# A change to a kernel

A Trainium2 kernel in raw Bass. Each change is traced through the code before it is run; then its result is given, and at the end why.

## The inputs

From the reference program:

~~~python
kernel_name = 'mk_conv_seq_d2_conv_nchw96_d1e003'
~~~

The reference program's inputs, by name, type and shape:

~~~text
x: float32 [16, 96, 64, 64]
L0_conv_fc1_w: float32 [96, 96]
L0_conv_fc1_b: float32 [96]
L0_conv_fc1_s: float32 [96]
L0_conv_fc1_t: float32 [96]
L0_conv_ew: float32 [192, 192]
L0_conv_eb: float32 [192]
L0_conv_es: float32 [192]
L0_conv_et: float32 [192]
L0_conv_fc2_w: float32 [96, 192]
L0_conv_fc2_b: float32 [96]
L0_conv_fc2_s: float32 [96]
L0_conv_fc2_t: float32 [96]
L1_conv_w1: float32 [576, 96]
L1_conv_g1: float32 [576]
L1_conv_b1: float32 [576]
L1_conv_m1: float32 [576]
L1_conv_v1: float32 [576]
L1_conv_wd: float32 [576, 1, 3, 3]
L1_conv_gd: float32 [576]
L1_conv_bd: float32 [576]
L1_conv_md: float32 [576]
L1_conv_vd: float32 [576]
L1_conv_w2: float32 [96, 576]
L1_conv_g2: float32 [96]
L1_conv_b2: float32 [96]
L1_conv_m2: float32 [96]
L1_conv_v2: float32 [96]
~~~

## The kernel

This version passes the check below.

~~~python
import concourse.bass as bass
from concourse import mybir
from contextlib import ExitStack
B, C, H, W = 16, 96, 64, 64
WS = 8
NODES = WS * WS
O = 2 * C
KN = 8
HID = 576
FULL, HALF = HID // 128, HID % 128
PAIRS = (H // WS) * (W // WS) // 2
CHUNKS = H // WS
PPC = PAIRS // CHUNKS
CW = WS * W
STRIP = 16
STRIPS = H // STRIP
SLOTS = PAIRS // STRIPS
TAPS = 9
PADW = W + 2
ONE128 = 128
NPAIRS, NSTRIPS = B * PAIRS, B * STRIPS
def valid(v, n):
    return not isinstance(v, int) or 0 <= v < n
def misc_jobs(b, p):
    t, i = p // SLOTS, p % SLOTS
    jobs = []
    half = p // 16
    bi = b + half
    c0 = 4 if half == 0 else 0
    q = p % 16
    if valid(bi, B):
        if 1 <= q <= 4:
            jobs.append(("fc1", bi, c0 + q - 1))
        if 2 <= q <= 5:
            jobs.append(("ssq", bi, c0 + q - 2))
        if 9 <= q <= 12:
            jobs.append(("inv", bi, c0 + q - 9))
    if p % 4 == 1:
        bc, c = (b, (p - 5) // 4) if p >= 5 else (b - 1, CHUNKS - 1)
        if valid(bc, B):
            jobs.append(("fc2", bc, c))
    s = STRIPS * b + t - 2
    if valid(s, NSTRIPS) and i <= FULL:
        jobs += [("w1", s, i, m) for m in range(3 if i < FULL else 2)]
    if valid(s - 1, NSTRIPS) and i >= 4:
        jobs.append(("w2", s - 1, i - 4))
    return jobs
def jobs_in(b, upto=PAIRS):
    return sum(len(misc_jobs(b, p)) for p in range(16 if b < 0 else 0, upto))
PER_IMAGE = jobs_in(1)
BEFORE = {-1: 0, 0: jobs_in(-1)}
BEFORE[1] = BEFORE[0] + jobs_in(0)
for _b in range(2, B):
    BEFORE[_b] = BEFORE[1] + (_b - 1) * PER_IMAGE
BEFORE[B] = BEFORE[B - 1] + jobs_in(B - 1)
def jobs_before(b):
    return BEFORE[b] if isinstance(b, int) else BEFORE[1] + (b - 1) * PER_IMAGE
def job_at(b, p, kind, which):
    n = 0
    for pp in range(16 if isinstance(b, int) and b < 0 else 0, PAIRS):
        for j in misc_jobs(b, pp):
            n += 1
            if pp == p and j[0] == kind and j[-1] == which and (kind != "w1" or j[2] == p % SLOTS):
                return jobs_before(b) + n
    raise AssertionError((b, p, kind, which))
def bank_of(b, p, k):
    if not isinstance(b, int):
        b = 1
    return (jobs_before(b) + jobs_in(b, p) + k) % 2
def when(b, p, ago):
    p -= ago
    return (b, p) if p >= 0 else (b - 1, p + PAIRS)
def taps_of(i):
    first = [(g, k) for k in range(1, TAPS) for g in (0, 1)]
    second = [(g, k) for k in range(1, TAPS) for g in (2, 3, 4)]
    mine = {2: first[0:5], 3: first[5:10], 4: first[10:16],
            5: second[0:5], 6: second[5:10], 7: second[10:15]}.get(i, [])
    previous = {0: second[15:20], 1: second[20:24]}.get(i, [])
    return mine, previous
def tap_number(s, g, k):
    k -= 1
    return s * 5 * (TAPS - 1) + (2 * k + g if g < 2 else 2 * (TAPS - 1) + 3 * k + g - 2) + 1
def due(count):
    return not isinstance(count, int) or count > 0
def build(nc, x, p97, p128, rows97, consts, consts128, consts16, out):
    f32, f16, u32 = mybir.dt.float32, mybir.dt.float16, mybir.dt.uint32
    ALU, ACT, AX = mybir.AluOpType, mybir.ActivationFunctionType, mybir.AxisListType
    ctx = ExitStack()
    with ctx:
        def sb(name, shape, dt=f32):
            return ctx.enter_context(nc.sbuf_tensor(name, shape, dt))
        def pb(name, shape):
            return ctx.enter_context(nc.psum_tensor(name, shape, f32))
        def sem(name):
            return ctx.enter_context(nc.semaphore(name))
        w97 = sb("w97", [C + 1, P97])
        w128 = sb("w128", [128, P128])
        cst = sb("cst", [128, CF])
        ones = sb("ones", [C, 1])
        onesq = sb("onesq", [128, 4 * PPC, C + 1])
        eye128 = sb("eye128", [128, 128])
        c16 = sb("c16", [128, C16], f16)
        wVU = sb("wVU", [C + 1, 2, O])
        l0sc = sb("l0sc", [C, 2])
        bn = sb("bn", [128, 3, 5])
        sc1, sh1 = sb("sc1", [128, 5]), sb("sh1", [128, 5])
        scd, shd = sb("scd", [128, 5]), sb("shd", [128, 5])
        sc2 = sb("sc2", [C, 2])
        tmp2 = sb("tmp2", [C, 2])
        zrow = sb("zrow", [128, W])
        expo = sb("expo", [128, 1])
        def col97(k):
            return w97[0:C, k:k + 1]
        fc1T = w97[0:C, 0:C]
        w1T = w97[0:C, C:C + HID]
        V97 = C + HID
        fc2T = w128[:, 0:3 * C].rearrange("p (k c) -> p k c", k=3)
        w2T = w128[:, 3 * C:8 * C].rearrange("p (g c) -> p g c", g=5)
        wd = w128[:, 8 * C:8 * C + 45].rearrange("p (g k) -> p g k", g=5)
        bnp = w128[:, 8 * C + 45:8 * C + 85].rearrange("p (n g) -> p n g", n=8)
        o_ = 8 * C + 85
        fc2s_row, g2_row, v2_row = (w128[:, o_ + k * C:o_ + (k + 1) * C] for k in range(3))
        nbias = cst[:, 0:1]
        maskw = cst[:, 1:17].rearrange("p (win k) -> p win k", win=2)
        onerow = cst[C:C + 1, 17:17 + NODES]
        eye = cst[:, 81:81 + NODES]
        I2 = c16[:, 0:NODES]
        Imask = c16[0:64, 64:128]
        negI = c16[0:64, 192:256]
        LK = c16[0:32, 256:256 + KN * 128].rearrange("p (k m) -> p k m", k=KN)
        xin = sb("xin", [C, 2, 4 * CW])
        xres = sb("xres", [C, 4, CW])
        y = sb("y", [C + 1, CHUNKS, CW])
        xn = sb("xn", [C + 1, CHUNKS, CW])
        ysq = sb("ysq", [C, 2, CW])
        ssq = sb("ssq", [128, 4 * PPC])
        clamped = sb("clamped", [128, 4 * PPC])
        inv = sb("inv", [128, 4 * PPC])
        sqn = sb("sqn", [128, 4 * PPC])
        diag = sb("diag", [128, 2, PPC, 128])
        invb = sb("invb", [C + 1, 2, CW])
        top8 = sb("top8", [128, 2, 8])
        idx = sb("idx", [128, 2, 8], u32)
        feat = sb("feat", [128, 2, 2, 2 * KN], f16)
        featT = sb("featT", [32, 2, NODES], f16)
        VU = sb("VU", [128, 2, 2, O])
        MV = sb("MV", [128, 2, 2, KN + 1, NODES])
        g = sb("g", [128, 2, 3, KN + 1, NODES])
        gflat = g[:, 0].rearrange("p c k n -> p (c k n)")
        c16f = gflat[:, 0:C16]
        r97 = g[0:C + 1, 1].rearrange("p c k n -> p (c k n)")[:, 0:3 * O]
        hid = sb("hid", [128, 2, PPC, 3, NODES])
        x1 = sb("x1", [C, H, W])
        hpad = sb("hpad", [128, 5, STRIP + 2, PADW])
        acc = sb("acc", [128, 2, 5, STRIP * W])
        res = sb("res", [C, 2, CW])
        pmisc = [pb(f"pmisc{k}", [128, 512]) for k in range(2)]
        pscore = pb("pscore", [128, 512])
        pself = pb("pself", [128, 512])
        pone = pb("pone", [128, KN, NODES])
        pvu = pb("pvu", [128, 512])
        pg = [pb(f"pg{k}", [128, 512]) for k in range(2)]
        param_load, consts_ready, bn_sqrt_in, bn_sqrt_out = (sem(n) for n in (
            "param_load", "consts_ready", "bn_sqrt_in", "bn_sqrt_out"))
        dve_setup, act_setup = sem("dve_setup"), sem("act_setup")
        xin_load = [sem(f"xin_load{k}") for k in range(2)]
        xres_load = [sem(f"xres_load{k}") for k in range(4)]
        store_done = [sem(f"store_done{k}") for k in range(2)]
        misc_ready, misc_evac = sem("misc_ready"), sem("misc_evac")
        ysq_ready, pool_step, inv_ready, diag_ready, xn_ready = (sem(n) for n in (
            "ysq_ready", "pool_step", "inv_ready", "diag_ready", "xn_ready"))
        score_ready, top8_ready, idx_ready, a_ready, feat_ready = (sem(n) for n in (
            "score_ready", "top8_ready", "idx_ready", "a_ready", "feat_ready"))
        featT_ready, featT_evac, onehot_in, onehot_ready = (sem(n) for n in (
            "featT_ready", "featT_evac", "onehot_in", "onehot_ready"))
        vu_ready, vu_evac, gather_ready, self_ready, gelu_done, self_gelu = (sem(n) for n in (
            "vu_ready", "vu_evac", "gather_ready", "self_ready", "gelu_done", "self_gelu"))
        sp_passed, pool_passed, dve_passed = sem("sp_passed"), sem("pool_passed"), sem("dve_passed")
        hid_ready, tap0_done, tap_done, relu_done = (sem(n) for n in (
            "hid_ready", "tap0_done", "tap_done", "relu_done"))
        block = ctx.enter_context(nc.Block())
        def image_loop(eng, image, tail):
            image(-1, 16, PAIRS)
            image(0, 0, PAIRS)
            with eng.Fori(1, B - 1) as b:
                image(b, 0, PAIRS)
            image(B - 1, 0, PAIRS)
            image(B, 0, tail)
        @block.sync
        def _(sp):
            sp.dma_start(w97[:, :], p97).then_inc(param_load, 16)
            sp.dma_start(w128[:, :], p128).then_inc(param_load, 16)
            sp.dma_start(r97[:, :], rows97).then_inc(param_load, 16)
            sp.dma_start(cst[:, :], consts).then_inc(param_load, 16)
            sp.dma_start(eye128[:, :], consts128).then_inc(param_load, 16)
            sp.dma_start(c16f[:, :], consts16).then_inc(param_load, 16)
            xv = x.rearrange("b c row col -> b c (row col)")
            ov = out.rearrange("b c row col -> b c (row col)")
            def load_half(b, h):
                sp.dma_start(xin[:, h, :], xv[b, :, h * 4 * CW:(h + 1) * 4 * CW]).then_inc(xin_load[h], 16)
            def load_res(b, c):
                sp.dma_start(xres[:, c % 4, :], xv[b, :, c * CW:(c + 1) * CW]).then_inc(xres_load[c % 4], 16)
            load_half(0, 0)
            load_half(0, 1)
            def image(b, p0, p1):
                for p in range(p0, p1):
                    t, i = p // SLOTS, p % SLOTS
                    if p in (1, 6) and valid(b, B) and valid(b + 1, B):
                        h = p // 6
                        if due(count := CHUNKS * b + 4 * h + 4):
                            sp.wait_ge(ysq_ready, count)
                        sp.sem_inc(sp_passed, 1)
                        load_half(b + 1, h)
                    if isinstance(b, int) and b == -1 and p >= 28:
                        load_res(0, p - 28)
                    if p % 4 == 2:
                        bc, c = (b, (p - 6) // 4) if p >= 6 else (b - 1, CHUNKS - 1)
                        bl, cl = (bc, c + 4) if c < 4 else (bc + 1, c - 4)
                        if valid(bc, B) and valid(bl, B):
                            fb, fp = when(b, p, 1)
                            sp.wait_ge(misc_evac, job_at(fb, fp, "fc2", c))
                            sp.sem_inc(sp_passed, 1)
                            load_res(bl, cl)
                    for s, cc, at in ((STRIPS * b + t - 3, 0, 6), (STRIPS * b + t - 4, 1, 0)):
                        if i == at and valid(s, NSTRIPS):
                            fb, fp = when(b, p, 1)
                            sp.wait_ge(misc_evac, job_at(fb, fp, "w2", 2 * cc + 1))
                            sp.sem_inc(sp_passed, 1)
                            tt = (t - 3 if cc == 0 else t - 4) % STRIPS
                            bb = b - 1 if (t - 3 - cc) < 0 else b
                            c = 2 * tt + cc
                            sp.dma_start(ov[bb, :, c * CW:(c + 1) * CW], res[:, cc, :]).then_inc(store_done[cc], 16)
            image_loop(sp, image, TAIL)
            for k in range(2):
                sp.wait_ge(store_done[k], 16 * NSTRIPS)
        @block.gpsimd
        def _(pool):
            pool.wait_ge(consts_ready, 1)
            def inverse_norms(b, p, bi, h):
                n = 2 * bi + h
                fb, fp = when(b, p, 2)
                if due(count := job_at(fb, fp, "ssq", 4 * h + 3)):
                    pool.wait_ge(misc_evac, count)
                if due(count := 4 * n):
                    pool.wait_ge(diag_ready, count)
                pool.sem_inc(pool_passed, 1)
                nc.gpsimd.tensor_scalar(clamped[:, :], ssq[:, :], 1e-24, None, ALU.max).then_inc(pool_step, 1)
                pool.wait_ge(pool_step, 3 * n + 1)
                nc.gpsimd.tensor_tensor(inv[:, :], clamped[:, :], expo[:, 0:1].to_broadcast([128, 4 * PPC]),
                                        ALU.pow).then_inc(pool_step, 1)
                pool.wait_ge(pool_step, 3 * n + 2)
                nc.gpsimd.tensor_tensor(sqn[:, :], ssq[:, :], inv[:, :], ALU.mult).then_inc(pool_step, 1)
                pool.wait_ge(pool_step, 3 * n + 3)
                if due(count := 4 * n):
                    pool.wait_ge(xn_ready, count)
                pool.sem_inc(pool_passed, 1)
                nc.gpsimd.tensor_scalar(onesq[:, :, C], sqn[:, :], -0.5, None, ALU.mult).then_inc(inv_ready, 1)
            def image(b, p0, p1):
                for p in range(p0, p1):
                    if p % 16 == 7:
                        h = 1 if p == 7 else 0
                        bi = b if h else b + 1
                        if valid(bi, B):
                            inverse_norms(b, p, bi, h)
            image_loop(pool, image, TAIL)
        @block.tensor
        def _(pe):
            def shared_job(b, p, k, job):
                n = jobs_before(b) + jobs_in(b if isinstance(b, int) else 1, p) + k
                if due(count := n - 1):
                    pe.wait_ge(misc_evac, count)
                ps = pmisc[bank_of(b, p, k)]
                kind = job[0]
                if kind == "fc1":
                    bi, c = job[1:]
                    if c % 4 == 0:
                        if due(count := 16 * (bi + 1)):
                            pe.wait_ge(xin_load[c // 4], count)
                    last = nc.tensor.matmul(ps[0:C, :], fc1T, xin[:, c // 4, (c % 4) * CW:(c % 4 + 1) * CW],
                                            start=True, stop=True)
                elif kind == "ssq":
                    bi, c = job[1:]
                    if due(count := CHUNKS * bi + c + 1):
                        pe.wait_ge(ysq_ready, count)
                    for j in range(PPC):
                        last = nc.tensor.matmul(ps[:, j:j + 1], ysq[:, c % 2, j * 128:(j + 1) * 128], ones[:, :],
                                                start=True, stop=True)
                elif kind == "inv":
                    bi, c = job[1:]
                    if due(count := CHUNKS * bi + c + 1):
                        pe.wait_ge(diag_ready, count)
                    for j in range(PPC):
                        last = nc.tensor.matmul(ps[0:C + 1, j * 128:(j + 1) * 128], onesq[:, (c % 4) * PPC + j, :],
                                                diag[:, c % 2, j, :], start=True, stop=True)
                elif kind == "fc2":
                    bc, c = job[1:]
                    if due(count := PAIRS * bc + PPC * (c + 1)):
                        pe.wait_ge(hid_ready, count)
                    hc = hid[:, c % 2]
                    pw = ps[0:C, :].rearrange("p (q win n) -> p q win n", q=PPC, win=2)
                    for w in range(2):
                        nc.tensor.matmul(pw[:, :, w, :], fc2T[:, 1 + w, :], hc[:, :, 2, :], start=(w == 0),
                                         stop=False)
                    nc.tensor.matmul(ps[0:C, :].rearrange("p (q n) -> p q n", q=PPC), fc2T[:, 0, :],
                                     hc[:, :, 0:2, :].rearrange("p q win n -> p q (win n)"), start=False, stop=False)
                    pe.wait_ge(xres_load[c % 4], 16 * (2 * bc + c // 4 + 1))
                    last = nc.tensor.matmul(ps[0:C, :].rearrange("p (win row col) -> p win row col", win=WS, row=WS),
                                            eye128[0:C, 0:C],
                                            xres[:, c % 4, :].rearrange("p (row win col) -> p win row col", row=WS,
                                                                        win=WS), start=False, stop=True)
                elif kind == "w1":
                    s, gr, m = job[1:]
                    t = (p // SLOTS - 2) % STRIPS
                    if gr == 0 and m == 0:
                        c = min(2 * t + 2, CHUNKS - 1)
                        fb, fp = when(b, p, 3 if c % 2 == 0 else 7)
                        pe.wait_ge(misc_evac, job_at(fb, fp, "fc2", c))
                    top = STRIP * t - 1
                    if gr < FULL:
                        r0, r1 = 6 * m, 6 * m + 6
                        lo, hi = max(top + r0, 0), min(top + r1, H)
                        o = (lo - top - r0) * W
                        last = nc.tensor.matmul(ps[:, o:o + (hi - lo) * W], w1T[:, gr * 128:(gr + 1) * 128],
                                                x1[:, lo:hi, :], start=True, stop=True)
                    else:
                        for u in range(2):
                            first = top + 8 * u + 5 * m
                            lo, hi = max(first, 0), min(first + 5, H)
                            o = (lo - first) * W
                            last = nc.tensor.matmul(ps[64 * u:64 * u + 64, o:o + (hi - lo) * W],
                                                    w1T[:, FULL * 128:HID], x1[:, lo:hi, :], start=True, stop=True)
                else:
                    s, q = job[1:]
                    par = (p // SLOTS - 3) % 2
                    if q == 0:
                        if due(count := 5 * (s + 1)):
                            pe.wait_ge(relu_done, count)
                    for gr in range(FULL):
                        nc.tensor.matmul(ps[0:C, 0:4 * W], w2T[:, gr, :], acc[:, par, gr, q * 4 * W:(q + 1) * 4 * W],
                                         start=(gr == 0), stop=False)
                    u = 64 * (q // 2)
                    nc.tensor.matmul(ps[0:C, 0:4 * W], w2T[u:u + 64, FULL, :],
                                     acc[u:u + 64, par, FULL, (q % 2) * 4 * W:(q % 2 + 1) * 4 * W],
                                     start=False, stop=False)
                    row = STRIP * ((p // SLOTS - 3) % STRIPS) + 4 * q
                    last = nc.tensor.matmul(ps[0:C, 0:4 * W], eye128[0:C, 0:C], x1[:, row:row + 4, :],
                                            start=False, stop=True)
                last.then_inc(misc_ready, 1)
            def pair(p):
                p %= PAIRS
                return p // PPC, (p % PPC) * 128
            def scores(b, P, p):
                c, o = pair(p)
                if o == 0:
                    if due(count := CHUNKS * b + p // PPC + 1):
                        pe.wait_ge(xn_ready, count)
                if due(count := P):
                    pe.wait_ge(idx_ready, count)
                S = pscore[:, 0:NODES]
                for w in range(2):
                    cols = xn[0:C + 1, c, o + 64 * w:o + 64 * w + 64]
                    Sw = S[64 * w:64 * w + 64, :]
                    nc.tensor.matmul(Sw, cols[0:C, :], cols[0:C, :], start=True, stop=False)
                    nc.tensor.matmul(Sw, onerow, cols[C:C + 1, :], start=False, stop=False)
                    last = nc.tensor.matmul(Sw, Imask, negI, start=False, stop=True)
                last.then_inc(score_ready, 1)
            def feature_transpose(P, p):
                if due(count := P + 1):
                    pe.wait_ge(feat_ready, count)
                if due(count := P - 1):
                    pe.wait_ge(self_gelu, count)
                nc.tensor.matmul(pself[0:32, 256:320], feat[:, p % 2].rearrange("p f n -> p (f n)"), I2,
                                 start=True, stop=True).then_inc(featT_ready, 1)
            def expand(P, p):
                if due(count := P + 1):
                    pe.wait_ge(featT_evac, count)
                if due(count := P):
                    pe.wait_ge(onehot_ready, count)
                for k in range(KN):
                    last = nc.tensor.matmul(pone[:, k, :], LK[:, k, :], featT[:, p % 2, :], start=True, stop=True)
                last.then_inc(onehot_in, 1)
            def values(P, p):
                c, o = pair(p)
                if due(count := P):
                    pe.wait_ge(vu_evac, count)
                nc.tensor.matmul(pvu[:, 0:O], y[:, c, o:o + 128], wVU[:, 0, :], start=True, stop=True)
                for w in range(2):
                    last = nc.tensor.matmul(pvu[64 * (1 - w):64 * (1 - w) + 64, O:2 * O],
                                            y[:, c, o + 64 * w:o + 64 * w + 64], wVU[:, 1, :], start=True, stop=True)
                last.then_inc(vu_ready, 1)
            def gather(P, p, part):
                n = 3 * P + part
                if due(count := n - 1):
                    pe.wait_ge(gelu_done, count)
                ps = pg[(3 * p + part) % 2]
                r = p % 2
                cols = [MV[:, r, w, 0:KN, :].rearrange("p k n -> p (k n)") for w in range(2)]
                if part < 2:
                    last = nc.tensor.matmul(ps[:, :], VU[:, r, part, 0:ONE128], cols[part], start=True, stop=True)
                else:
                    for w in range(2):
                        last = nc.tensor.matmul(ps[64 * w:64 * w + 64, :], VU[:, r, w, ONE128:O], cols[w],
                                                start=True, stop=True)
                last.then_inc(gather_ready, 1)
            def gather_self(P, p):
                r = p % 2
                for w in range(2):
                    nc.tensor.matmul(pself[:, 64 * w:64 * w + 64], VU[:, r, w, 0:ONE128], MV[:, r, w, KN, :],
                                     start=True, stop=True)
                for w in range(2):
                    last = nc.tensor.matmul(pself[64 * w:64 * w + 64, 128:192], VU[:, r, w, ONE128:O],
                                            MV[:, r, w, KN, :], start=True, stop=True)
                last.then_inc(self_ready, 1)
            pe.wait_ge(consts_ready, 1)
            def image(b, p0, p1):
                for p in range(p0, p1):
                    P = PAIRS * b + p
                    jobs = misc_jobs(b, p)
                    early = len(jobs) // 2
                    if valid(P + 1, NPAIRS):
                        feature_transpose(P + 1, p + 1)
                    if valid(P, NPAIRS):
                        if due(count := P + 1):
                            pe.wait_ge(onehot_ready, count)
                        if due(count := P + 1):
                            pe.wait_ge(vu_evac, count)
                        gather(P, p, 0)
                    if valid(P + 2, NPAIRS):
                        scores(b, P + 2, p + 2)
                    if valid(P + 1, NPAIRS):
                        expand(P + 1, p + 1)
                    if valid(P, NPAIRS):
                        gather(P, p, 1)
                    if valid(P + 1, NPAIRS):
                        values(P + 1, p + 1)
                    for k in range(early):
                        shared_job(b, p, k, jobs[k])
                    if valid(P, NPAIRS):
                        gather(P, p, 2)
                        gather_self(P, p)
                    for k in range(early, len(jobs)):
                        shared_job(b, p, k, jobs[k])
            image_loop(pe, image, TAIL)
        @block.scalar
        def _(act):
            def shared_evac(b, p, k, job):
                n = jobs_before(b) + jobs_in(b if isinstance(b, int) else 1, p) + k
                ps = pmisc[bank_of(b, p, k)]
                kind = job[0]
                act.wait_ge(misc_ready, n + 1)
                if kind == "fc1":
                    bi, c = job[1:]
                    if due(count := PAIRS * (bi - 1) + PPC * (c + 1)):
                        act.wait_ge(vu_ready, count)
                    if due(count := CHUNKS * (bi - 1) + c + 1):
                        act.wait_ge(xn_ready, count)
                    src = ps[0:C, :].rearrange("p (row win col) -> p row win col", row=WS, win=WS)
                    dst = y[0:C, c, :].rearrange("p (win row col) -> p row win col", win=WS, row=WS)
                    nc.scalar.activation(dst, src, ACT.Identity, bias=l0sc[:, 0:1],
                                         scale=col97(V97 + 1)).then_inc(misc_evac, 1)
                    act.wait_ge(misc_evac, n + 1)
                    nc.scalar.activation(ysq[:, c % 2, :], y[0:C, c, :], ACT.Square).then_inc(ysq_ready, 1)
                elif kind == "ssq":
                    bi, c = job[1:]
                    if c % 4 == 0:
                        if due(count := 2 * bi + c // 4):
                            act.wait_ge(inv_ready, count)
                    nc.scalar.activation(ssq[:, (c % 4) * PPC:(c % 4 + 1) * PPC], ps[:, 0:PPC],
                                         ACT.Copy).then_inc(misc_evac, 1)
                elif kind == "inv":
                    bi, c = job[1:]
                    if due(count := CHUNKS * bi + c - 1):
                        act.wait_ge(xn_ready, count)
                    nc.scalar.activation(invb[:, c % 2, :], ps[0:C + 1, :], ACT.Copy).then_inc(misc_evac, 1)
                elif kind == "fc2":
                    bc, c = job[1:]
                    src = ps[0:C, :].rearrange("p (win row col) -> p win row col", win=WS, row=WS)
                    dst = x1[:, c * WS:(c + 1) * WS, :].rearrange("p row (win col) -> p win row col", win=WS)
                    nc.scalar.activation(dst, src, ACT.Identity, bias=l0sc[:, 1:2]).then_inc(misc_evac, 1)
                elif kind == "w1":
                    s, gr, m = job[1:]
                    t = (p // SLOTS - 2) % STRIPS
                    if m == 0:
                        if due(count := tap_number(s - 1, gr, TAPS - 1)):
                            act.wait_ge(tap_done, count)
                    sc, sh = sc1[:, gr:gr + 1], sh1[:, gr:gr + 1]
                    if gr < FULL:
                        r0, r1 = 6 * m, 6 * m + 6
                        if t == 0 and m == 0:
                            r0 = 1
                            nc.scalar.activation(hpad[:, gr, 0, 1:W + 1], zrow[:, :], ACT.Copy)
                        if t == STRIPS - 1 and m == 2:
                            r1 -= 1
                            nc.scalar.activation(hpad[:, gr, STRIP + 1, 1:W + 1], zrow[:, :], ACT.Copy)
                        o = (r0 - 6 * m) * W
                        nc.scalar.activation(hpad[:, gr, r0:r1, 1:W + 1],
                                             ps[:, o:o + (r1 - r0) * W].rearrange("p (row col) -> p row col", col=W),
                                             ACT.Relu, bias=sh, scale=sc).then_inc(misc_evac, 1)
                    else:
                        edge = 0 if (t == 0 and m == 0) else 1 if (t == STRIPS - 1 and m == 1) else None
                        if edge is None:
                            nc.scalar.activation(hpad[:, gr, 5 * m:5 * m + 5, 1:W + 1],
                                                 ps[:, 0:5 * W].rearrange("p (row col) -> p row col", col=W),
                                                 ACT.Relu, bias=sh, scale=sc).then_inc(misc_evac, 1)
                        else:
                            zr = 9 * edge
                            h = 64 * edge
                            nc.scalar.activation(hpad[h:h + 64, gr, zr, 1:W + 1], zrow[h:h + 64, :], ACT.Copy)
                            for u in range(2):
                                r0, r1 = 5 * m, 5 * m + 5
                                if u == edge:
                                    r0, r1 = (1, 5) if edge == 0 else (5, 9)
                                o = (r0 - 5 * m) * W
                                h = 64 * u
                                last = nc.scalar.activation(
                                    hpad[h:h + 64, gr, r0:r1, 1:W + 1],
                                    ps[h:h + 64, o:o + (r1 - r0) * W].rearrange("p (row col) -> p row col", col=W),
                                    ACT.Relu, bias=sh[h:h + 64, :], scale=sc[h:h + 64, :])
                            last.then_inc(misc_evac, 1)
                    if m == (2 if gr < FULL else 1):
                        act.wait_ge(misc_evac, n + 1)
                        rows = STRIP if gr < FULL else STRIP // 2
                        nc.scalar.activation(
                            acc[:, t % 2, gr, 0:rows * W].rearrange("p (row col) -> p row col", col=W),
                            hpad[:, gr, 0:rows, 0:W], ACT.Copy, scale=wd[:, gr, 0:1]).then_inc(tap0_done, 1)
                else:
                    s, q = job[1:]
                    cc = q // 2
                    if q % 2 == 0:
                        if due(count := 16 * s):
                            act.wait_ge(store_done[cc], count)
                    nc.scalar.activation(res[:, cc, (q % 2) * 4 * W:(q % 2 + 1) * 4 * W], ps[0:C, 0:4 * W],
                                         ACT.Identity, bias=sc2[:, 1:2]).then_inc(misc_evac, 1)
            def featT_copy(P, p):
                act.wait_ge(featT_ready, P + 1)
                if due(count := P - 1):
                    act.wait_ge(onehot_in, count)
                nc.scalar.activation(featT[:, p % 2, :], pself[0:32, 256:320], ACT.Copy).then_inc(featT_evac, 1)
            def onehot(P, p):
                act.wait_ge(onehot_in, P + 1)
                if due(count := P - 1):
                    act.wait_ge(self_ready, count)
                for w in range(2):
                    h = 64 * w
                    last = nc.scalar.activation(MV[h:h + 64, p % 2, w, 0:KN, :], pone[h:h + 64, :, :], ACT.Relu,
                                                bias=nbias[h:h + 64, :], scale=1.0)
                last.then_inc(onehot_ready, 1)
            def vu_copy(P, p):
                act.wait_ge(vu_ready, P + 1)
                r = p % 2
                nc.scalar.activation(VU[0:64, r, 0, :], pvu[0:64, 0:O], ACT.Copy)
                nc.scalar.activation(VU[64:128, r, 0, :], pvu[64:128, O:2 * O], ACT.Copy)
                nc.scalar.activation(VU[0:64, r, 1, :], pvu[0:64, O:2 * O], ACT.Copy)
                nc.scalar.activation(VU[64:128, r, 1, :], pvu[64:128, 0:O], ACT.Copy).then_inc(vu_evac, 1)
            def gelu(P, p, part):
                act.wait_ge(gather_ready, 3 * P + part + 1)
                if part == 0:
                    if due(count := P - 1):
                        act.wait_ge(hid_ready, count)
                nc.scalar.activation(g[:, p % 2, part, 0:KN, :],
                                     pg[(3 * p + part) % 2][:, :].rearrange("p (k n) -> p k n", k=KN),
                                     ACT.Gelu).then_inc(gelu_done, 1)
            def gelu_self(P, p):
                act.wait_ge(self_ready, P + 1)
                nc.scalar.activation(g[:, p % 2, :, KN, :],
                                     pself[:, 0:192].rearrange("p (c n) -> p c n", c=3),
                                     ACT.Gelu).then_inc(self_gelu, 1)
            def relu2(b, p, s, par, groups):
                for gr in groups:
                    if due(count := tap_number(s, gr, TAPS - 1)):
                        act.wait_ge(tap_done, count)
                    n = STRIP * W if gr < FULL else STRIP * W // 2
                    nc.scalar.activation(acc[:, par, gr, 0:n], acc[:, par, gr, 0:n], ACT.Relu,
                                         bias=shd[:, gr:gr + 1], scale=scd[:, gr:gr + 1]).then_inc(relu_done, 1)
            def diagonals(bi, c):
                act.wait_ge(inv_ready, 2 * bi + c // 4 + 1)
                for j in range(PPC):
                    k = (c % 4) * PPC + j
                    last = nc.scalar.activation(diag[:, c % 2, j, :], eye128[:, :], ACT.Copy, scale=inv[:, k:k + 1])
                last.then_inc(diag_ready, 1)
            act.wait_ge(bn_sqrt_in, 4)
            nc.scalar.activation(v2_row, v2_row, ACT.Sqrt).then_inc(bn_sqrt_out, 1)
            nc.scalar.activation(bn[:, 0:2, :], bn[:, 0:2, :], ACT.Sqrt).then_inc(bn_sqrt_out, 1)
            nc.scalar.activation(tmp2[:, 0:1], tmp2[:, 0:1], ACT.Sqrt).then_inc(bn_sqrt_out, 1)
            act.wait_ge(consts_ready, 1)
            def image(b, p0, p1):
                for p in range(p0, p1):
                    t, i = p // SLOTS, p % SLOTS
                    P = PAIRS * b + p
                    jobs = misc_jobs(b, p)
                    early = len(jobs) // 2
                    h = 1 if p < 16 else 0
                    bi = b if h else b + 1
                    if valid(P + 1, NPAIRS):
                        featT_copy(P + 1, p + 1)
                    if valid(P, NPAIRS):
                        gelu(P, p, 0)
                    if valid(P + 1, NPAIRS):
                        onehot(P + 1, p + 1)
                    if valid(P, NPAIRS):
                        gelu(P, p, 1)
                    if valid(P + 1, NPAIRS):
                        vu_copy(P + 1, p + 1)
                    for k in range(early):
                        shared_evac(b, p, k, jobs[k])
                    if 8 <= p % 16 <= 11 and valid(bi, B):
                        diagonals(bi, 4 * h + p % 16 - 8)
                    if valid(P, NPAIRS):
                        gelu(P, p, 2)
                        gelu_self(P, p)
                    for k in range(early, len(jobs)):
                        shared_evac(b, p, k, jobs[k])
                    s = STRIPS * b + t - 2
                    if i == 5 and valid(s, NSTRIPS):
                        relu2(b, p, s, t % 2, (0, 1))
                    if i == 2 and valid(s - 1, NSTRIPS):
                        relu2(b, p, s - 1, (t - 1) % 2, (2, 3, 4))
            image_loop(act, image, TAIL)
        @block.vector
        def _(dve):
            steps = [0]
            def step(ins):
                steps[0] += 1
                ins.then_inc(dve_setup, 1)
                dve.wait_ge(dve_setup, steps[0])
            dve.wait_ge(param_load, 96)
            nc.vector.memset(hpad[:, :, :, :], 0.0)
            nc.vector.memset(zrow[:, :], 0.0)
            nc.vector.memset(expo[:, :], -0.5)
            nc.vector.memset(ones[:, :], 1.0)
            nc.vector.memset(onesq[:, :, :], 1.0)
            nc.vector.memset(y[C:C + 1, :, :], 1.0)
            step(nc.vector.tensor_copy(c16[:, :], c16f[:, :]))
            for r in range(2):
                for w in range(2):
                    v, u = 64 * w, 64 * (1 - w)
                    nc.vector.tensor_copy(MV[v:v + 64, r, w, KN, :], eye[v:v + 64, :])
                    step(nc.vector.tensor_copy(MV[u:u + 64, r, w, :, :],
                                               eye[u:u + 64, :].unsqueeze(1).to_broadcast([64, KN + 1, NODES])))
            es = r97[:, 0:O]
            step(nc.vector.tensor_tensor(wVU[:, 1, :], r97[:, O:2 * O], r97[:, 2 * O:3 * O], ALU.subtract))
            step(nc.vector.tensor_tensor(wVU[:, 1, :], wVU[:, 1, :], es, ALU.mult))
            step(nc.vector.tensor_tensor(wVU[:, 0, :], r97[:, 2 * O:3 * O], es, ALU.mult))
            step(nc.vector.tensor_tensor(wVU[C:C + 1, 1, :], wVU[C:C + 1, 1, :],
                                         w97[C:C + 1, 0:O], ALU.add))
            for k, v in ((0, V97), (1, V97 + 3)):
                step(nc.vector.tensor_tensor(l0sc[:, k:k + 1], col97(v), col97(v + 1), ALU.mult))
                step(nc.vector.tensor_tensor(l0sc[:, k:k + 1], l0sc[:, k:k + 1], col97(v + 2), ALU.add))
            EPS = 1e-5
            nc.vector.tensor_scalar(bn[:, 0, :], bnp[:, 3, :], EPS, None, ALU.add).then_inc(bn_sqrt_in, 1)
            nc.vector.tensor_scalar(bn[:, 1, :], bnp[:, 7, :], EPS, None, ALU.add).then_inc(bn_sqrt_in, 1)
            nc.vector.tensor_scalar(tmp2[:, 0:1], col97(V97 + 9), EPS, None, ALU.add).then_inc(bn_sqrt_in, 1)
            nc.vector.tensor_scalar(v2_row, v2_row, EPS, None, ALU.add).then_inc(bn_sqrt_in, 1)
            dve.wait_ge(bn_sqrt_out, 3)
            step(nc.vector.reciprocal(bn[:, 0:2, :], bn[:, 0:2, :]))
            step(nc.vector.reciprocal(tmp2[:, 0:1], tmp2[:, 0:1]))
            for k, (sc, sh) in enumerate(((sc1, sh1), (scd, shd))):
                step(nc.vector.tensor_tensor(sc[:, :], bnp[:, 4 * k, :], bn[:, k, :], ALU.mult))
                step(nc.vector.tensor_tensor(sh[:, :], bnp[:, 4 * k + 2, :], sc[:, :], ALU.mult))
                step(nc.vector.tensor_tensor(sh[:, :], bnp[:, 4 * k + 1, :], sh[:, :], ALU.subtract))
            step(nc.vector.reciprocal(v2_row, v2_row))
            step(nc.vector.tensor_tensor(g2_row, g2_row, v2_row, ALU.mult))
            step(nc.vector.tensor_tensor(fc2T, fc2T, fc2s_row.unsqueeze(1).to_broadcast([128, 3, C]), ALU.mult))
            step(nc.vector.tensor_tensor(w2T, w2T, g2_row.unsqueeze(1).to_broadcast([128, 5, C]), ALU.mult))
            step(nc.vector.tensor_tensor(sc2[:, 0:1], col97(V97 + 6), tmp2[:, 0:1], ALU.mult))
            step(nc.vector.tensor_tensor(sc2[:, 1:2], col97(V97 + 8), sc2[:, 0:1], ALU.mult))
            nc.vector.tensor_tensor(sc2[:, 1:2], col97(V97 + 7), sc2[:, 1:2], ALU.subtract).then_inc(consts_ready, 1)
            def neighbours(P, p):
                r = p % 2
                if due(count := P + 1):
                    dve.wait_ge(score_ready, count)
                dve.sem_inc(dve_passed, 1)
                nc.vector.max(top8[:, r, :], pscore[:, 0:NODES]).then_inc(top8_ready, 1)
                if due(count := P + 1):
                    dve.wait_ge(top8_ready, count)
                dve.sem_inc(dve_passed, 1)
                nc.vector.max_index(idx[:, r, :], top8[:, r, :], pscore[:, 0:NODES]).then_inc(idx_ready, 1)
            def features(P, p):
                r = p % 2
                if due(count := P + 1):
                    dve.wait_ge(idx_ready, count)
                if due(count := P - 1):
                    dve.wait_ge(featT_ready, count)
                fa = feat[:, r, 0, :].rearrange("p (win k) -> p win k", win=2)
                fb = feat[:, r, 1, :].rearrange("p (win k) -> p win k", win=2)
                nc.vector.scalar_tensor_tensor(out=fa, in0=idx[:, r, :].unsqueeze(1).to_broadcast([128, 2, KN]),
                                               scalar=-32.0, in1=maskw, op0=ALU.add, op1=ALU.mult).then_inc(a_ready, 1)
                if due(count := P + 1):
                    dve.wait_ge(a_ready, count)
                nc.vector.scalar_tensor_tensor(out=fb, in0=fa, scalar=-1.0, in1=fa, op0=ALU.mult,
                                               op1=ALU.mult).then_inc(feat_ready, 1)
            def normalise(b, p, bi, c):
                fb, fp = when(b, p, 1)
                if due(count := job_at(fb, fp, "inv", c)):
                    dve.wait_ge(misc_evac, count)
                if due(count := PAIRS * (bi - 1) + PPC * (c + 1)):
                    dve.wait_ge(score_ready, count)
                nc.vector.tensor_tensor(xn[:, c, :], y[:, c, :], invb[:, c % 2, :], ALU.mult).then_inc(xn_ready, 1)
            def maxima(P, p):
                c, j, r = (p % PAIRS) // PPC, p % PPC, p % 2
                if due(count := P + 1):
                    dve.wait_ge(self_gelu, count)
                nc.vector.tensor_reduce(hid[:, c % 2, j, :, :], g[:, r].rearrange("p c k n -> p c n k"),
                                        op=ALU.max, axis=AX.X).then_inc(hid_ready, 1)
            def tap(s, sp_, gr, k):
                dy, dx = k // 3, k % 3
                n = STRIP if gr < FULL else STRIP // 2
                src = hpad[:, gr, dy:dy + n, dx:dx + W]
                dst = acc[:, sp_, gr, 0:n * W].rearrange("p (row col) -> p row col", col=W)
                wk = wd[:, gr, k:k + 1]
                if k == 1:
                    dve.wait_ge(tap0_done, 5 * s + gr + 1)
                else:
                    dve.wait_ge(tap_done, tap_number(s, gr, k - 1))
                nc.vector.scalar_tensor_tensor(out=dst, in0=src, scalar=wk, in1=dst, op0=ALU.mult,
                                               op1=ALU.add).then_inc(tap_done, 1)
            def image(b, p0, p1):
                for p in range(p0, p1):
                    t, i = p // SLOTS, p % SLOTS
                    P = PAIRS * b + p
                    s = STRIPS * b + t - 2
                    mine, previous = taps_of(i)
                    taps = [(s, t % 2, gr, k) for gr, k in mine if valid(s, NSTRIPS)]
                    taps += [(s - 1, (t - 1) % 2, gr, k) for gr, k in previous if valid(s - 1, NSTRIPS)]
                    new = valid(P + 2, NPAIRS)
                    for a in taps[:2]:
                        tap(*a)
                    h = 1 if p < 16 else 0
                    bi = b if h else b + 1
                    if 10 <= p % 16 <= 13 and valid(bi, B):
                        normalise(b, p, bi, 4 * h + p % 16 - 10)
                    if new:
                        neighbours(P + 2, p + 2)
                    for a in taps[2:3]:
                        tap(*a)
                    if new:
                        features(P + 2, p + 2)
                    for a in taps[3:]:
                        tap(*a)
                    if valid(P - 1, NPAIRS):
                        maxima(P - 1, p - 1)
            image_loop(dve, image, TAIL)
TAIL = 3 * SLOTS + 1
P97 = C + HID + 12
P128 = 11 * C + 45 + 40
CF = 81 + NODES
C16 = 256 + KN * 128
def kernel(**inputs):
    import numpy as np
    import concourse.bacc as bacc
    from concourse.bass_utils import run_bass_kernel_spmd as run
    f = {k: np.ascontiguousarray(v) for k, v in inputs.items()}
    def l0(n):
        return f["L0_conv_" + n]
    def l1(n):
        return f["L1_conv_" + n]
    def grouped(v):
        v = v.reshape(HID, -1)
        full = v[:FULL * 128].reshape(FULL, 128, -1).transpose(1, 0, 2)
        half = np.concatenate([v[FULL * 128:]] * 2, 0)[:, None, :]
        return np.concatenate([full, half], 1)
    p97 = np.zeros((C + 1, P97), np.float32)
    p97[:C, :C] = l0("fc1_w").T
    p97[:C, C:C + HID] = l1("w1").T
    p97[C, :O] = l0("et")
    names = [l0("fc1_b"), l0("fc1_s"), l0("fc1_t"), l0("fc2_b"), l0("fc2_s"), l0("fc2_t"),
             l1("g2"), l1("b2"), l1("m2"), l1("v2")]
    for k, v in enumerate(names):
        p97[:C, C + HID + k] = v
    fc2T = l0("fc2_w").T
    zeros = np.zeros((O - ONE128, C), np.float32)
    p128 = np.concatenate([
        fc2T[:ONE128], np.concatenate([fc2T[ONE128:], zeros], 0), np.concatenate([zeros, fc2T[ONE128:]], 0),
        grouped(l1("w2").T).reshape(128, -1), grouped(l1("wd")).reshape(128, -1),
    ] + [grouped(l1(n)).reshape(128, 5) for n in ("g1", "b1", "m1", "v1", "gd", "bd", "md", "vd")]
        + [np.broadcast_to(v, (128, C)) for v in (l0("fc2_s"), l1("g2"), l1("v2"))], 1)
    ewT = l0("ew").T
    rows97 = np.zeros((C + 1, 3 * O), np.float32)
    rows97[:, :O] = l0("es")
    rows97[:C, O:2 * O] = ewT[:C]
    rows97[C, O:2 * O] = l0("eb")
    rows97[:C, 2 * O:] = ewT[C:]
    j = np.arange(128) % NODES - 32
    eye = np.eye(NODES, dtype=np.float32)
    cst = np.zeros((128, CF), np.float32)
    cst[:, 0] = 1 - j * j
    cst[:64, 1:9] = 1
    cst[64:, 9:17] = 1
    cst[:, 17:81] = 1
    cst[:, 81:] = np.concatenate([eye, eye], 0)
    c16 = np.zeros((128, C16), np.float32)
    c16[:, 0:64] = np.concatenate([eye, eye], 0)
    c16[:64, 64:192] = np.concatenate([eye, eye], 1)
    c16[:64, 192:256] = -8 * eye
    lk = np.zeros((2, 2, KN, KN, 2, NODES), np.float32)
    for w in range(2):
        for k in range(KN):
            lk[0, w, k, k, w] = 2 * j[:NODES]
            lk[1, w, k, k, w] = 1
    c16[:32, 256:] = lk.reshape(32, -1)
    arrays = {"x": f["x"], "p97": p97, "p128": np.ascontiguousarray(p128), "rows97": rows97, "consts": cst,
              "consts128": np.eye(128, dtype=np.float32), "consts16": c16}
    nc = bacc.Bacc("TRN2", target_bir_lowering=False, num_devices=1)
    args = [nc.dram_tensor(f"in_{n}_dram", a.shape, mybir.dt.from_np(a.dtype), kind="ExternalInput").ap()
            for n, a in arrays.items()]
    out = nc.dram_tensor("out_0_dram", f["x"].shape, mybir.dt.float32, kind="ExternalOutput").ap()
    build(nc, *args, out)
    r = run(nc, [{f"in_{n}_dram": a for n, a in arrays.items()}], core_ids=[0])
    return r.results[0]["out_0_dram"]
~~~

## The check

Each version is built for the chip and then run in the instruction-level simulator with its race detector on. The run must end, and the outputs must be finite and agree with the reference within bounds. A version can fail by a data race, a semaphore race, a deadlock, NaN or inf, wrong values, a read of memory that it has not written, or a refusal by the build. The simulator fills memory that was never written with NaN and refuses most reads of bytes that still belong to an earlier tile.

## Change 1, to the kernel above

~~~diff
--- before.py
+++ after.py
@@ -45,6 +45,8 @@
     if valid(s - 1, NSTRIPS) and i >= 4:
         jobs.append(("w2", s - 1, i - 4))
     return jobs
+def part_of(jobs, part):
+    return [k for k in range(len(jobs)) if k * 4 // len(jobs) == part]
 def jobs_in(b, upto=PAIRS):
     return sum(len(misc_jobs(b, p)) for p in range(16 if b < 0 else 0, upto))
 PER_IMAGE = jobs_in(1)
@@ -367,8 +369,10 @@
             def feature_transpose(P, p):
                 if due(count := P + 1):
                     pe.wait_ge(feat_ready, count)
-                if due(count := P - 1):
+                if due(count := P - 2):
                     pe.wait_ge(self_gelu, count)
+                if due(count := P):
+                    pe.wait_ge(featT_evac, count)
                 nc.tensor.matmul(pself[0:32, 256:320], feat[:, p % 2].rearrange("p f n -> p (f n)"), I2,
                                  start=True, stop=True).then_inc(featT_ready, 1)
             def expand(P, p):
@@ -404,6 +408,7 @@
                 last.then_inc(gather_ready, 1)
             def gather_self(P, p):
                 r = p % 2
+                pe.wait_ge(featT_evac, P + 3 if not isinstance(P, int) else min(P + 3, NPAIRS))
                 for w in range(2):
                     nc.tensor.matmul(pself[:, 64 * w:64 * w + 64], VU[:, r, w, 0:ONE128], MV[:, r, w, KN, :],
                                      start=True, stop=True)
@@ -416,9 +421,6 @@
                 for p in range(p0, p1):
                     P = PAIRS * b + p
                     jobs = misc_jobs(b, p)
-                    early = len(jobs) // 2
-                    if valid(P + 1, NPAIRS):
-                        feature_transpose(P + 1, p + 1)
                     if valid(P, NPAIRS):
                         if due(count := P + 1):
                             pe.wait_ge(onehot_ready, count)
@@ -426,19 +428,26 @@
                             pe.wait_ge(vu_evac, count)
                         gather(P, p, 0)
                     if valid(P + 2, NPAIRS):
-                        scores(b, P + 2, p + 2)
+                        feature_transpose(P + 2, p + 2)
+                    if valid(P + 3, NPAIRS):
+                        scores(b, P + 3, p + 3)
                     if valid(P + 1, NPAIRS):
                         expand(P + 1, p + 1)
+                    for k in part_of(jobs, 0):
+                        shared_job(b, p, k, jobs[k])
                     if valid(P, NPAIRS):
                         gather(P, p, 1)
+                    for k in part_of(jobs, 1):
+                        shared_job(b, p, k, jobs[k])
                     if valid(P + 1, NPAIRS):
                         values(P + 1, p + 1)
-                    for k in range(early):
+                    if valid(P, NPAIRS):
+                        gather(P, p, 2)
+                    for k in part_of(jobs, 2):
                         shared_job(b, p, k, jobs[k])
                     if valid(P, NPAIRS):
-                        gather(P, p, 2)
                         gather_self(P, p)
-                    for k in range(early, len(jobs)):
+                    for k in part_of(jobs, 3):
                         shared_job(b, p, k, jobs[k])
             image_loop(pe, image, TAIL)
         @block.scalar
@@ -588,27 +597,31 @@
                     t, i = p // SLOTS, p % SLOTS
                     P = PAIRS * b + p
                     jobs = misc_jobs(b, p)
-                    early = len(jobs) // 2
                     h = 1 if p < 16 else 0
                     bi = b if h else b + 1
-                    if valid(P + 1, NPAIRS):
-                        featT_copy(P + 1, p + 1)
                     if valid(P, NPAIRS):
                         gelu(P, p, 0)
+                    if valid(P + 2, NPAIRS):
+                        featT_copy(P + 2, p + 2)
                     if valid(P + 1, NPAIRS):
                         onehot(P + 1, p + 1)
+                    for k in part_of(jobs, 0):
+                        shared_evac(b, p, k, jobs[k])
                     if valid(P, NPAIRS):
                         gelu(P, p, 1)
-                    if valid(P + 1, NPAIRS):
-                        vu_copy(P + 1, p + 1)
-                    for k in range(early):
+                    for k in part_of(jobs, 1):
                         shared_evac(b, p, k, jobs[k])
                     if 8 <= p % 16 <= 11 and valid(bi, B):
                         diagonals(bi, 4 * h + p % 16 - 8)
+                    if valid(P + 1, NPAIRS):
+                        vu_copy(P + 1, p + 1)
                     if valid(P, NPAIRS):
                         gelu(P, p, 2)
+                    for k in part_of(jobs, 2):
+                        shared_evac(b, p, k, jobs[k])
+                    if valid(P, NPAIRS):
                         gelu_self(P, p)
-                    for k in range(early, len(jobs)):
+                    for k in part_of(jobs, 3):
                         shared_evac(b, p, k, jobs[k])
                     s = STRIPS * b + t - 2
                     if i == 5 and valid(s, NSTRIPS):
@@ -722,19 +735,20 @@
                     mine, previous = taps_of(i)
                     taps = [(s, t % 2, gr, k) for gr, k in mine if valid(s, NSTRIPS)]
                     taps += [(s - 1, (t - 1) % 2, gr, k) for gr, k in previous if valid(s - 1, NSTRIPS)]
-                    new = valid(P + 2, NPAIRS)
-                    for a in taps[:2]:
+                    new = valid(P + 3, NPAIRS)
+                    ahead = 0 if i == 2 else 2
+                    for a in taps[:ahead]:
                         tap(*a)
                     h = 1 if p < 16 else 0
                     bi = b if h else b + 1
                     if 10 <= p % 16 <= 13 and valid(bi, B):
                         normalise(b, p, bi, 4 * h + p % 16 - 10)
                     if new:
-                        neighbours(P + 2, p + 2)
-                    for a in taps[2:3]:
+                        neighbours(P + 3, p + 3)
+                    for a in taps[ahead:3]:
                         tap(*a)
                     if new:
-                        features(P + 2, p + 2)
+                        features(P + 3, p + 3)
                     for a in taps[3:]:
                         tap(*a)
                     if valid(P - 1, NPAIRS):
~~~

### Trace

1. Hunks in order.
   - `part_of` splits the job list into four runs.
   - `feature_transpose` now waits self_gelu at P-2 and adds featT_evac at P (bank pself).
   - `gather_self` gains a wait on featT_evac at min(P+3, NPAIRS).
   - PE loop: transpose moves to P+2 after gather 0, scores to P+3, jobs in four runs, gather 2 before run 2 (pself, pscore, pone, pmisc, pvu, pg).
   - ACT loop: featT_copy to P+2 after gelu 0, vu_copy after the diagonals, jobs in four runs.
   - DVE loop: neighbours and features to P+3 (top8, idx, feat), and no taps ahead of them in slot 2.

2. Does `part_of` keep every job once and in order? `k * 4 // len(jobs) == part` is monotone in k and lies in 0..3. With len 1 the job is in part 0; with len 5 the parts are 0,0,1,2,3. An empty list gives an empty range, so there is no division by zero. `bank_of` and the counts use k and are untouched. PE and ACT both emit runs 0..3, so misc_ready and misc_evac numbering holds.

3. pself, middle trip P=100. PE issues transpose(102). It waits feat_ready 103, self_gelu 100 (gelu_self(99) done) and featT_evac 102 (featT_copy(101) done). Thus the bank has no ACT reader left. ACT then runs featT_copy(102) after featT_ready 103. gather_self(100) waits featT_evac 103, which is that copy. gelu_self(100) waits self_ready 101. Does a reader meet a writer in this bank? Each handover has a wait. `start=True` in gather_self clears written bits over the bank, but the transpose result has been copied and nothing accumulates onto it.

4. pself, last trips. At P=509 the wait is min(512,512). At P=510 and 511 it stays 512, which featT_copy(511), issued in trip 509, supplies, so there is no endless wait. But transpose(512) and (513) do not exist, and with them goes the self_gelu wait. What orders gather_self(510) after gelu_self(509)? gather part 2 has n=1532 and waits gelu_done 1531, which gelu(510, part 0) supplies. ACT issued that after gelu_self(509) on one strict FIFO queue, and it is a later ACT instruction whose completion is counted. The same reasoning covers 511 with 1534. Inside the symbolic loop P reaches 479, so P+3 = 482 needs no cap.

5. First trips. scores(0) at P=-3, p=29: `pair(32)` gives chunk 0, offset 0, and the xn_ready count is -8+8+1 = 1. normalise of chunk 0 ran at p=26. features(0) follows in that trip. P=-2 runs transpose(0), feat_ready 1, and featT_copy(0). P=-1 runs expand(0), featT_evac 1, onehot(0), values(0), vu_copy(0). P=0 runs gather(0), with onehot_ready 1 and vu_evac 1 available. gather_self(0) waits featT_evac 3; copies 0, 1, 2 are issued in trips -2, -1, 0, the last before any gelu_self(0). It closes.

6. Do the two-deep buffers still suffice one trip further ahead?
   - feat: features(P+3) overwrites the slot of P+1 and waits featT_ready P+2, so transpose(P+1) has finished.
   - featT: copy(P+2) overwrites the slot of P and waits onehot_in P+1, so expand(P), issued in trip P-1, is complete. expand(P+1) reads the other slot after featT_evac P+2.
   - idx and top8: max(P+3) reuses the top8 slot of P+1, whose reader max_index(P+1) DVE has waited for at idx_ready P+2, and max_index(P+3) reuses the idx slot, whose reader features(P+1) DVE has waited for at a_ready P+2. Its feature output was read by transpose(P+1), and features(P+2) has waited on its own idx. The new reads wait top8_ready and idx_ready P+4.
   - pscore: scores(P+3) waits idx_ready P+3, so max_index(P+2) is done.
   - Parity of p+3 past 31 stays right because PAIRS = 32 is even.

7. xn timing. Chunk 4 is first scored at p=13 (p+3=16) and needs xn_ready 8b+5, normalised at p=10. Chunk 5 is scored at p=17, normalised at p=11. The next image's chunk 0 is scored at p=29, normalised at p=26. Conversely, normalise(c=3) at p=29 waits score_ready 32b+16 and c=7 at p=13 waits 32b; both lie earlier. So neither order blocks the other.

8. Cycle search in trip P.
   - PE: gather0, transpose(P+2), scores(P+3), expand(P+1), run 0, gather1, run 1, values(P+1), gather2, run 2, gather_self, run 3.
   - ACT: gelu0, copy(P+2), onehot(P+1), run 0, gelu1, run 1, vu_copy(P+1), gelu2, run 2, gelu_self, run 3. The consumers follow the producers in the same order.
   - gather1 needs gelu_done 3P, from trip P-1; gather2 needs 3P+1, which is gelu0(P). values needs vu_evac P+1, from the previous trip.
   - For its pmisc bank a job needs only the evacuation of the job two before it, placed on ACT before anything later on PE.
   - DVE neighbours(P+3) waits scores, whose own waits concern earlier DVE trips. gelu0(P) waits hid_ready P-1, from maxima(P-2) in DVE trip P-1; that trip needs no ACT work of trip P.

9. Job-specific waits after moving forward. fc2 at p=5 may now be in run 0, and needs hid_ready 32b+4, maxima(3) in DVE trip 4. The inv job at q=9+c needs diagonals(c) of trip 8+c. diagonals(c) overwrite a slot read by inv job c-2, evacuated on ACT in trip 7+c. w1 with m=0 waits on fc2 from three or seven trips ago. w2 waits relu_done. All sources are in earlier trips.

10. MV and VU reuse. onehot(P+1) waits self_ready P. vu_copy(P+1) overwrites the slot of P-1 and waits vu_ready P+2; values(P+1) is issued after gather_self(P-1), and the Trainium skill states that matmuls complete in program order. pvu is guarded by vu_evac P+1.

11. Taps in slot 2. With `ahead` = 0 the slices [:0], [0:3], [3:] cover each tap once; otherwise [:2], [2:3], [3:] do. The first tap k=1 of groups 0 and 1 needs tap0_done from slots 0 and 1. relu2 in slot 2 handles strip s-1, whose last taps are in slot 1. w1 for group 2 needs those same older taps. Delay causes no cycle, and the tap_done numbering keeps its order.

12. Operands are the same tiles and shapes as before, so legality and space do not change. The riskiest new access is transpose(P+2) into pself amid two kinds of ACT reads; `pe.wait_ge(featT_evac, count)` and the gather_self wait close it, with gelu_done serving at the tail. No fault was found; the forecast is a pass.

Verdict before the run: it passes the check (chance of passing: 90 in 100).

### Result

The version passed the check.

## Why change 1 passed

A near version failed with a data race:

~~~text
PsumBankConflict: PSUM bank conflict (core 0): PE WRITE(pself) and the earlier Activation READ(pself) both use PSUM bank 3, partitions 0-31, and nothing orders them: the earlier instruction is Activation instruction #36 and engine PE is only synchronized with Activation instructions through #35.
Prior Instruction I-5967 : ACT Activation wait:S[featT_ready]>=1 out=[dt.float16@featT_set:[[128, 32], [1, 64]]] in=[dt.float32@pself_set+256:[[512, 32], [1, 64]], 0, 1, 0] func=ActivationFunctionType.Copy  update:S[featT_evac]++1
[cut]
~~~

From that version to this one (the hunks that bear on the fault; 5 others are left out):

~~~diff
--- before.py
+++ after.py
@@ -370,4 +372,6 @@
                 if due(count := P - 2):
                     pe.wait_ge(self_gelu, count)
+                if due(count := P):
+                    pe.wait_ge(featT_evac, count)
                 nc.tensor.matmul(pself[0:32, 256:320], feat[:, p % 2].rearrange("p f n -> p (f n)"), I2,
                                  start=True, stop=True).then_inc(featT_ready, 1)
~~~

`feature_transpose` now runs one pair further ahead and comes before `expand(P + 1, p + 1)`. In the passing kernel, `expand` waited on `featT_evac` for the previous copy before PE issued the next transpose, so PE had already seen ACT finish reading `pself`. The new order removes that cover: in trip -1, transpose(1) comes before expand(0).

The changed version closes the gap with `if due(count := P): pe.wait_ge(featT_evac, count)`, so transpose(1) waits for count 1, which is featT_copy(0).

The near version lacks exactly this wait. Its message names the ACT read with `wait:S[featT_ready]>=1`, which is copy(0), against a PE write of `pself` in bank 3. The PE instruction is not printed; it is likely transpose(1), the next PE write of `pself`. The job split in the same diff orders nothing here.

The rule comes from the message, and the PSUM page agrees: accesses by two engines to one bank and quadrant need a semaphore between them.

The other readers are covered too. `gather_self` waits for copy(P+2), and self_gelu P-2 covers gelu_self before a transpose. For P = 510 and 511, with no transpose left, the gelu_done wait in gather part 2 stands behind the older gelu_self on ACT's queue.

On a chip. No chip run of this version is shown, and a pass in the simulator leaves that open.

The trace in hindsight. The forecast was right. Step 3 names the line the near version lacks, at transpose(102), where the self_gelu wait already covers featT_copy(101); the line decides at transpose(1), which step 5 does not mention. Step 4 treats the last trips. Step 9 has two false statements. "fc2 at p=5 may now be in run 0": ssq always precedes it there, so it is k=1, in run 1 of three jobs, or run 2 of two jobs at b=0. "w1 with m=0 waits on fc2" is too wide: the code has `if gr == 0 and m == 0`. Neither alters the conclusion, since maxima(3) is in DVE trip 4. The pass settles, for the simulator, the doubts on cycles in steps 8 and 11 and the tail order in step 4.

To carry over. When a PE write to a PSUM bank is moved ahead of another PE instruction, check whether that instruction's wait was what ordered the write after the bank's last ACT read, and whether the moved write now waits on that evacuation itself.
